# A change to a kernel

A Trainium2 kernel in Tile. Each change is traced through the code before it is run; then its result is given, and at the end why.

## The inputs

From the reference program:

~~~python
kernel_name = 'mk_xattn_seq_d2_seqx_r4_93c8c7'
~~~

The reference program's inputs, by name, type and shape:

~~~text
x: float32 [4, 512, 320]
ctx_768: float32 [4, 1601, 192]
L0_xattn_n1_g: float32 [320]
L0_xattn_n1_b: float32 [320]
L0_xattn_q1: float32 [320, 320]
L0_xattn_k1: float32 [320, 320]
L0_xattn_v1: float32 [320, 320]
L0_xattn_o1_w: float32 [320, 320]
L0_xattn_o1_b: float32 [320]
L0_xattn_n2_g: float32 [320]
L0_xattn_n2_b: float32 [320]
L0_xattn_q2: float32 [320, 320]
L0_xattn_k2: float32 [192, 320]
L0_xattn_v2: float32 [192, 320]
L0_xattn_o2_w: float32 [320, 320]
L0_xattn_o2_b: float32 [320]
L0_xattn_n3_g: float32 [320]
L0_xattn_n3_b: float32 [320]
L0_xattn_ff_w1: float32 [320, 2560]
L0_xattn_ff_b1: float32 [2560]
L0_xattn_ff_w2: float32 [1280, 320]
L0_xattn_ff_b2: float32 [320]
L1_xattn_n1_g: float32 [320]
L1_xattn_n1_b: float32 [320]
L1_xattn_q1: float32 [320, 320]
L1_xattn_k1: float32 [320, 320]
L1_xattn_v1: float32 [320, 320]
L1_xattn_o1_w: float32 [320, 320]
L1_xattn_o1_b: float32 [320]
L1_xattn_n2_g: float32 [320]
L1_xattn_n2_b: float32 [320]
L1_xattn_q2: float32 [320, 320]
L1_xattn_k2: float32 [192, 320]
L1_xattn_v2: float32 [192, 320]
L1_xattn_o2_w: float32 [320, 320]
L1_xattn_o2_b: float32 [320]
L1_xattn_n3_g: float32 [320]
L1_xattn_n3_b: float32 [320]
L1_xattn_ff_w1: float32 [320, 2560]
L1_xattn_ff_b1: float32 [2560]
L1_xattn_ff_w2: float32 [1280, 320]
L1_xattn_ff_b2: float32 [320]
~~~

## The kernel

This version passes the check below. Parts that the changes do not touch are left out, as marked.

~~~python
from collections import deque
from contextlib import ExitStack
import concourse.bass as bass
import concourse.tile as tile
from concourse import mybir
from concourse.masks import make_identity
from concourse._compat import with_exitstack
F32 = mybir.dt.float32
F32R = mybir.dt.float32r
I32 = mybir.dt.int32
AF = mybir.ActivationFunctionType
ALU = mybir.AluOpType
AX = mybir.AxisListType
PSUM = bass.MemoryType.PSUM
B, N, D = 4, 512, 320
S2, CTX = 1601, 192
H, DH = 20, 16
FF = 4 * D
L = 2
EPS = 1e-5
P = 128
NQ = N // P
W = N // 2
G, HG = 5, 4
GD = HG * DH
SLOT = 32
GT = GD // SLOT
VW = DH + 1
NC2 = (S2 + P - 1) // P
DK = [(0, 0, 112), (1, 112, 112), (2, 224, 96)]
CK = [(0, 0, 96), (1, 96, 96)]
KB = CTX // 32
QT = (NC2 - 1) * 32
TAIL = S2 - 4 * QT
PIECE = 140
HALF = (QT + 32) // 2
NHC = FF // P
AHEAD = 8
PARTS = [(0, 2 * HG), (2 * HG, H)]
FK = [(0, 0, P), (1, P, P)]
REST = D - 2 * P
NAMES = (
    "n1_g n1_b q1 k1 v1 o1_w o1_b n2_g n2_b q2 k2 v2 o2_w o2_b n3_g n3_b ff_w1 ff_b1 ff_w2 ff_b2"
).split()
class Pace:
    def __init__(self):
        self.at = {"PE": 0.0, "ACT": 0.0, "DVE": 0.0}
        self.free = [i * 1e-6 for i in range(8)]
        self.ready = [0.0] * 8
        self.bank_of = {}
        self.tiles = {}
        self.mode = None
        self.opens = {}
    def first(self):
        i = min(range(8), key=lambda i: self.free[i])
        assert self.free[i] < 1e8, self.bank_of
        return i
    def give(self, i, t):
        self.bank_of = {n: k for n, k in self.bank_of.items() if k != i}
        self.bank_of[t.tensor.name] = i
        self.opens[i] = self.free[i]
        self.free[i] = 1e9
    def unread(self, t):
        b = self.bank_of[t.tensor.name]
        self.free[b] = self.ready[b]
    def see(self, r):
        i = r.ins
        kind = type(i).__name__
        banks = {self.bank_of.get(x.bass_ap.tensor.name) for x in list(i.ins) + list(i.outs) if hasattr(x, "bass_ap")}
        banks.discard(None)
        sizes = []
        for x in list(i.outs) + list(i.ins):
            if hasattr(x, "bass_ap"):
                n = 1
                for _, k in list(x.ap)[1:]:
                    n *= k
                sizes.append(n)
        if kind == "InstMatmult":
            (b,) = banks
            mode = tuple(i.tile_size or (P, P))
            if mode != self.mode:
                self.at["PE"] = max([self.at["PE"], *self.tiles.values()]) + 0.25
                self.tiles, self.mode = {}, mode
            pos = tuple(i.tile_position or (0, 0))
            self.at["PE"] = max(self.at["PE"], self.opens.get(b, 0.0) + 0.1)
            one = i.ins[0].dtype == F32R
            cost = max(sizes[0] * (1 if one else 4) / 2280, 0.06)
            self.tiles[pos] = max(self.tiles.get(pos, 0.0), self.at["PE"]) + cost
            self.ready[b] = self.tiles[pos]
            return r
        eng = "ACT" if "Activat" in str(i.engine) else "DVE"
        n = max(sizes)
        cost, more, late = (0.112 + n / 1400, 0.16, 0.1) if eng == "ACT" else (0.065 + n / 960, 0.16, 0.17)
        if eng == "DVE" and not banks:
            cost = 0.13 + n / 5900 if "Transpose" in kind else 0.18 + n / 960
        start = max([self.at[eng]] + [self.ready[b] + late for b in banks])
        self.at[eng] = start + cost
        for b in banks:
            self.free[b] = start + cost + more
        return r
def slices(n, k):
    out, at = [], 0
    for i in range(k):
        w = n // k + (i < n % k)
        out.append((at, w))
        at += w
    return out
@with_exitstack
def kernel_body(ctx: ExitStack, tc: tile.TileContext, x, context, ws, out):
    nc = tc.nc
    dma = nc.sync.dma_start
    const = ctx.enter_context(tc.tile_pool(name="const", bufs=1))
    wpool = ctx.enter_context(tc.tile_pool(name="weights", bufs=1))
    one = ctx.enter_context(tc.tile_pool(name="one", bufs=1))
    two = ctx.enter_context(tc.tile_pool(name="two", bufs=2))
    three = ctx.enter_context(tc.tile_pool(name="three", bufs=3))
    dram = ctx.enter_context(tc.tile_pool(name="dram", bufs=1, space=bass.MemoryType.DRAM))
    ps = ctx.enter_context(tc.tile_pool(name="ps", bufs=1, space=PSUM))
    pace_of = Pace()
    see = pace_of.see
    def bank(name, shape=(P, 512)):
        i = pace_of.first()
        t = ps.tile(list(shape), F32, tag=f"bank{i}", name=name)
        pace_of.give(i, t)
        return t
    ctx.enter_context(tc.manual_schedule())
    ident = const.tile([P, P], F32, name="ident")
    make_identity(nc, ident)
    mvs = [const.tile([P, 6, 2], F32, name=f"mv{i}") for i in range(2)]
    for mv in mvs:
        nc.gpsimd.memset(mv[:, NQ:], 1.0)
    columns_of = const.tile([P, NC2 * H * VW + SLOT - VW], F32, name="vals")
    nc.gpsimd.memset(columns_of, 1.0)
    vals = columns_of[:, : NC2 * H * VW].rearrange("p (c h w) -> p c h w", h=H, w=VW)
    nmax = [const.tile([P, (HG + 1) * NQ], F32, name=f"nmax{i}") for i in range(2)]
    for nm in nmax:
        nc.gpsimd.memset(nm[:, HG * NQ :], 0.0)
    kbuf = [const.tile([P, 4 * QT + P], F32, name=f"kT{i}") for i in range(4)]
    qbuf = [const.tile([P, 2, 2, N // 2], F32, name=f"q{i}") for i in range(5)]
    mrows = [const.tile([P, N], F32, name=f"m{i}") for i in range(2)]
    for m in mrows:
        nc.gpsimd.memset(m, 0.0)
    units_of = const.tile([P, P], F32, name="units")
# ... lines 144 to 147 left out
    xrows = [const.tile([P, NQ * D + W3 - D], F32, name=f"x{b}") for b in range(B)]
# ... lines 149 to 152 left out
    def load_x(b):
        src = x[b].rearrange("(c p) d -> p c d", p=P)
        def part(t):
            dma(out=xs[b][:, t], in_=src[:, t])
            loaded[b] = clock["round"] if t == NQ - 1 else 1 << 30
        return [lambda t=t: part(t) for t in range(NQ)]
    wself = wpool.tile([P, 9 * D], F32, name="wself")
    wq1, wk1, wv1 = (wself[:, i * 3 * D : (i + 1) * 3 * D].rearrange("p (k d) -> p k d", d=D) for i in range(3))
    wo = wpool.tile([P, 3, D], F32, name="wo")
    w1 = wpool.tile([P, 2, 2 * FF], F32, name="w1")
# ... lines 163 to 167 left out
    w1r = wpool.tile([P, FF], F32, name="w1r")
    w2 = wpool.tile([P, NHC, D], F32, name="w2")
# ... lines 170 to 177 left out
    own = const.tile([P, 7, N], F32, name="pr")
# ... lines 179 to 185 left out
    def half_place():
        these = outs[at_place["kind"]]
        these.rotate(1)
        return these[0]
    def place():
        these = places[at_place["kind"]]
        at_place["i"] = (at_place["i"] + 1) % len(these)
        return these[at_place["i"]]
    b1 = wpool.tile([P, 2 * NHC], F32, name="b1")
    brow = [wpool.tile([P, D], F32, name=f"brow{i}") for i in range(2)]
    lng = [wpool.tile([P, 3], F32, name=f"lng{i}") for i in range(3)]
    lnb = [wpool.tile([P, 3], F32, name=f"lnb{i}") for i in range(3)]
    loads = deque()
    def now(fs):
        for f in fs:
            f()
    def load_rows(t, w, chunks):
        return [lambda k=k, at=at, n=n: dma(out=t[:n, k, :], in_=w[at : at + n, :]) for k, at, n in chunks]
    def load_columns(t, v, chunks):
        with nc.allow_non_contiguous_dma(reason="a vector's elements go to partitions"):
            for k, at, n in chunks:
                dma(out=t[:n, k : k + 1], in_=v[at : at + n].rearrange("(p o) -> p o", o=1))
    def load_row(t, v):
        dma(out=t, in_=v.rearrange("(o d) -> o d", o=1).to_broadcast([P, D]))
    def load_bias(l, i):
        if i > 2:
            l, i = l + 1, i - 3
        if l < L:
            load_row(brow[(3 * l + i) % 2], ws[l][("o1_b", "o2_b", "ff_b2")[i]])
    def load_norm(l, i):
        for t, v in ((lng[i], ws[l][f"n{i + 1}_g"]), (lnb[i], ws[l][f"n{i + 1}_b"])):
            load_columns(t, v, FK if i == 2 else DK)
            if i == 2:
                for half in range(2):
                    load_columns(t[half * REST :], v, [(2, 2 * P, REST)])
    def load_self(l):
        return [lambda: load_norm(l, 0)] + [
            f for t, n in ((wq1, "q1"), (wk1, "k1"), (wv1, "v1")) for f in load_rows(t, ws[l][n], DK)
        ]
    def load_out(l, name):
        return load_rows(wo, ws[l][name], DK)
    def load_cross(l):
        def quarter(t, n, i):
            dma(out=t[i * 32 : (i + 1) * 32], in_=ws[l][n].rearrange("(k p) d -> p k d", p=32))
        return (
            [lambda: load_norm(l, 1)]
            + load_rows(wq2, ws[l]["q2"], DK)
            + load_rows(wv2, ws[l]["v2"], CK)
            + [lambda t=t, n=n, i=i: quarter(t, n, i) for t, n in ((wk_q, "k2"), (wv_q, "v2")) for i in range(4)]
        )
    def load_ff(l):
        def small():
            load_norm(l, 2)
            with nc.allow_non_contiguous_dma(reason="a vector's elements go to partitions"):
                dma(out=b1, in_=ws[l]["ff_b1"].rearrange("(c p) -> p c", p=P))
        return [small]
    def load_first(l):
        def last_rows(half):
            dma(
                out=w1r[half * REST : (half + 1) * REST, :],
                in_=ws[l]["ff_w1"][2 * P :, half * FF : (half + 1) * FF],
            )
# ... lines 248 to 283 left out
        for kind in ("self", "cross"):
# ... lines 285 to 289 left out
    at = 0
# ... lines 291 to 297 left out
        u.before = attn[i - 1] if i else None
        u.m = (i % (2 * B * G)) % (B * G)
        u.early = u.cross and u.m == 0
# ... lines 301 to 310 left out
    clock = {"round": 0, "credit": 0.0, "lights": 0, "slots": 0, "tiles": None, "beside": True}
    ALIKE = ("project", "early", "proj", "values")
    LIGHT = 0.01
    stage = [0] * B
    start = {"on": True}
    def step_bank(shape, name):
        return bank(name, shape)
    def warm(n):
        ps = step_bank([P, 512], "wps")
        for _ in range(n):
            see(nc.tensor.matmul(ps[:, : 4 * P], lhsT=ident, rhs=fill, start=True, stop=True))
        pace_of.unread(ps)
    def yes():
        return True
    def add(chain, cost, f, due, ready=yes, soon=yes):
        chains[chain].append((cost if isinstance(cost, tuple) else (cost,), due, ready, soon, f))
    def late_by(n):
        if clock["tiles"] is None or sum(chains[n][0][0]) < 0.1:
            return 0
        return 0 if (n in ALIKE) == clock["tiles"] else 3
    def pick(heavy=True):
        heads = [
            (q[0][1] + late_by(n), n)
            for n, q in chains.items()
            if q and (heavy or sum(q[0][0]) < 0.1) and q[0][2]() and q[0][3]() and (q[0][0][0] != LIGHT or clock["lights"] > 0 and (clock["beside"] or q[0][1] <= clock["round"] + 0))
        ]
        return min(heads)[1] if heads else None
    def run(chain):
        costs, _, ready, _, f = chains[chain].popleft()
        assert ready(), chain
        f()
        clock["credit"] -= sum(costs)
    def pace():
        todo = []
        for q in chains.values():
            due = 1 << 30
            for costs, d, *_ in reversed(q):
                due = min(due, d)
                todo.append((due, sum(costs)))
        most = total = 0.0
        for due, cost in sorted(todo):
            total += cost
            most = max(most, total / max(1, due - clock["round"]))
        return most
    def next_cost():
        name = pick()
        return None if name is None else sum(chains[name][0][0])
    def tick():
        clock["round"] += 1
        clock["credit"] = max(-2.0, min(4.0, clock["credit"] + pace()))
    def steps(beside, lights=1):
        tick()
        clock["lights"], clock["slots"] = lights, 4
        clock["tiles"] = True if beside is None else None
        done = 0
        clock["beside"] = beside is not None
        heavy = True
        while True:
            name = pick(heavy)
            if name is None:
                break
            cost = sum(chains[name][0][0])
            if cost >= 0.1:
                share = (2.2, 1.1) if beside else (9.0, 9.0) if beside is False else (0.5, 0.75, 1.5)
                least = cost * share[done] if done < len(share) else 3.0
                if clock["credit"] < (3.0 if beside is False else least):
                    if beside is not None:
                        break
                    heavy = False
                    continue
                done += 1
                clock["beside"] = True
                if clock["tiles"] is not None:
# ... lines 384 to 390 left out
    def until(test, name):
        while not test():
            assert chains[name], name
            run(name)
    def guess_root(var, a=None):
        a, h, y = (
            a if i == 0 and a is not None else two.tile([P, 3, 3], F32, tag=f"root{i}", name=f"root{i}")[:, :, :2]
            for i in range(3)
        )
        z = two.tile([P, 6], F32, tag="root3", name="root3").rearrange("p (a b) -> p a b", b=2)
# ... lines 401 to 404 left out
        ))
        see(nc.vector.tensor_scalar(y.bitcast(I32), z.bitcast(I32), -1, 0x5F3759DF, ALU.mult, ALU.add))
        eng = nc.vector if start["on"] else nc.gpsimd
        eng.tensor_scalar(h, a, -0.5, None, ALU.mult)
        return h, y, z
    def better_root(h, y, z):
        eng = nc.vector if start["on"] else nc.gpsimd
        eng.tensor_tensor(z, y, y, ALU.mult)
        eng.tensor_tensor(z, z, h, ALU.mult)
        if start["on"]:
            eng.scalar_tensor_tensor(y, z, 1.5, y, ALU.add, ALU.mult)
            return
        eng.tensor_scalar(z, z, 1.5, None, ALU.add)
        eng.tensor_tensor(y, y, z, ALU.mult)
    hn_used = []
    readers = []
    def may_overwrite():
        return len(readers) < 2 or readers[-2]()
    def add_norm(l, b, i, put, done, due):
        xb = xs[b]
        s = {}
        def stats(t):
            if t == 0:
                hn_used.append(b)
                mvs.reverse()
                s["mv"] = mvs[0]
            if t == 0:
                s["plain"] = start["on"]
            if s["plain"]:
                st = three.tile([P, 6], F32, tag="st6", name="st6")
                see(nc.vector.bn_stats(st, xb[:, t, :]))
                see(nc.vector.bn_aggr(s["mv"][:, t, :], st))
                return
            if t == 0:
                s["st"] = two.tile([P, NQ, 6], F32, tag="st24", name="st24")
            see(nc.vector.bn_stats(s["st"][:, t, :], xb[:, t, :]))
        def join():
            s["round"] = -1
            if s["plain"]:
                return
            st, mv = s["st"], s["mv"]
            apart = two.tile([P, NQ], F32, tag="apart", name="apart")
            mean, var = mv[:, :NQ, 0], mv[:, :NQ, 1]
            nc.gpsimd.tensor_tensor(apart, st[:, :, 1], st[:, :, 4], ALU.subtract)
            nc.gpsimd.tensor_tensor(mean, st[:, :, 1], st[:, :, 4], ALU.add)
            nc.gpsimd.tensor_tensor(var, st[:, :, 2], st[:, :, 5], ALU.add)
            nc.gpsimd.tensor_tensor(apart, apart, apart, ALU.mult)
            nc.gpsimd.tensor_scalar(mean, mean, 0.5, None, ALU.mult)
            nc.gpsimd.tensor_scalar(apart, apart, 0.25, None, ALU.mult)
            nc.gpsimd.tensor_scalar(var, var, 1.0 / D, None, ALU.mult)
            nc.gpsimd.tensor_tensor(var, var, apart, ALU.add)
            s["a"] = two.tile([P, 3, 3], F32, tag="root0", name="root0")[:, :, :2]
            nc.gpsimd.tensor_scalar(s["a"], mv[:, :, 1], EPS, None, ALU.add)
            s["round"] = clock["round"]
        def root(step):
            if step == 0:
                s["root"] = guess_root(s["mv"][:, :, 1]) if s["plain"] else guess_root(None, s["a"])
                s["rstd"] = [s["root"][1][:, t // 2, t % 2 : t % 2 + 1] for t in range(NQ)]
            for _ in range(step + 1):
                better_root(*s["root"])
            s["round"] = clock["round"]
        first = i < 2 and b == 0 or i == 0 and (b == 1 or l == 0)
        groups_of = DK if i < 2 else FK + [(2, 2 * P, REST)]
        def normalise(t):
            if t == 0:
                s["turned"] = one.tile([P, 11 * NQ * SLOT], F32, tag="hn", name="hn")
            if first:
                to = s["turned"][:, t * D : (t + 1) * D]
            else:
                s["row"] = one.tile([P, D], F32, tag="row", name="row")
                to = s["row"]
            see(nc.vector.tensor_scalar(
                to, xb[:, t, :], s["mv"][:, t, 0:1], s["rstd"][t], ALU.subtract, ALU.mult,
            ))
            if first and not start["on"]:
                nc.gpsimd.tensor_tensor(xb[:, t, :], xb[:, t, :], brow[(3 * l + i) % 2], ALU.add)
            s["round"] = clock["round"]
        def turn_squares(t):
            blocks = s["turned"].rearrange("p (b t r) -> p b t r", t=NQ, r=SLOT)
            for k, at, n in groups_of:
                nb = (n + SLOT - 1) // SLOT
                see(nc.vector.transpose(
                    blocks[:, 4 * k : 4 * k + nb, t, :],
                    s["row"][:, at : at + nb * SLOT].rearrange("p (b r) -> p b r", r=SLOT),
                ))
            nc.gpsimd.tensor_tensor(xb[:, t, :], xb[:, t, :], brow[(3 * l + i) % 2], ALU.add)
            s["round"] = clock["round"]
        def send(j):
            if j == 0:
                s["hT"] = two.tile([P, 3, N], F32, tag="hT", name="hT")
                readers.append(done)
            nk = sum(n > j * SLOT for _, _, n in groups_of)
            for a in range(P // SLOT):
                rows = slice(a * SLOT, (a + 1) * SLOT)
                to = slice(j * SLOT, (j + 1) * SLOT)
                blocks = s["turned"].rearrange("p (b w) -> p b w", w=P)
                dma(out=s["hT"][to, :nk, a * P : (a + 1) * P], in_=blocks[rows, j : j + 4 * nk - 3 : 4, :])
                if i == 2 and j < 2:
                    to = slice(REST + j * SLOT, REST + (j + 1) * SLOT)
                    dma(out=s["hT"][to, 2, a * P : (a + 1) * P], in_=blocks[rows, 8 + j, :])
            if j == 3:
                hn_used.pop()
            s["round"] = clock["round"]
        def scale(k, n):
            n += REST if n == REST else 0
            hT = s["hT"][:n, k, :]
            see(nc.scalar.activation(hT, hT, AF.Identity, bias=lnb[i][:n, k : k + 1], scale=lng[i][:n, k : k + 1]))
            if k == 2:
                put(s["hT"])
        def turn(k, at, n):
            if k == 0:
                s["hT"] = two.tile([P, 3, N], F32, tag="hT", name="hT")
                readers.append(done)
            ps = step_bank([P, N], "hps")
            tokens = ps.rearrange("p (a t r) -> p t a r", t=NQ, r=SLOT)
            for t in range(NQ):
                see(nc.tensor.transpose(tokens[:n, t], s["turned"][:, t * D + at : t * D + at + n], ident))
            if k == 1 and start["on"]:
                see(nc.vector.tensor_scalar(
                    s["hT"][:n, k, :], ps[:n, :],
                    lng[i][:n, k : k + 1], lnb[i][:n, k : k + 1], ALU.mult, ALU.add,
                ))
            else:
                see(nc.scalar.activation(
                    s["hT"][:n, k, :], ps[:n, :], AF.Identity,
                    bias=lnb[i][:n, k : k + 1], scale=lng[i][:n, k : k + 1],
                ))
            if k == 2:
                hn_used.pop()
                put(s["hT"])
        for t in range(NQ):
            add(
                "norm", LIGHT, lambda t=t: stats(t), due - 28 + t,
                (lambda: stage[b] == 3 * l + i and not hn_used and b in loaded) if t == 0 else yes,
                (lambda: b == 0 or clock["round"] >= loaded[b] + 5) if t == 0 else yes,
            )
        add("norm", 0.0, join, due - 24)
        for step in range(2):
            add(
                "norm", 0.0 if step else LIGHT, lambda step=step: root(step), due - 24 + step, yes,
                lambda: clock["round"] > s["round"],
            )
        for t in range(NQ):
            add(
                "norm", LIGHT, lambda t=t: normalise(t), due - 20 + t, yes,
                (lambda: clock["round"] >= s["round"] + 1) if t == 0 else yes,
            )
            if not first:
                add("norm", LIGHT, lambda t=t: turn_squares(t), due - 20 + t)
        if first:
            for k, at, n in groups_of:
                add(
                    "norm", 0.58, lambda k=k, at=at, n=n: turn(k, at, n), due - 6 + 2 * k,
                    may_overwrite if k == 0 else yes, lambda: clock["round"] >= s["round"] + 1,
                )
            return
        for j in range(0, 4, 2):
            add(
                "norm", 0.0, lambda j=j: (send(j), send(j + 1)), due - 15 + j,
                may_overwrite if j == 0 else yes,
                lambda j=j: clock["round"] >= s["round"] + (1 if j == 0 else 0),
            )
        rest = 6 if i < 2 else 20 if b == 0 else 4
        for order, (k, _, n) in enumerate(groups_of):
            add(
                "norm", LIGHT, lambda k=k, n=n: scale(k, n), due - 6 + 2 * order, yes,
                lambda: clock["round"] >= s["round"] + rest,
            )
    CGRP = [(c0, min(2, NC2 - c0)) for c0 in range(0, NC2, 2)]
    ctx_in = {}
    def load_context(b, i):
        c0, n = CGRP[i]
        t = ctx_room[i % 2]
        rows = min(S2, (c0 + n) * P) - c0 * P
        full = rows // P
        if full:
            dma(
                out=t[:, :full, :],
                in_=context[b, c0 * P : (c0 + full) * P, :].rearrange("(c p) d -> p c d", p=P),
            )
        if rows % P:
            see(nc.vector.memset(t[rows % P // SLOT * SLOT :, full, :], 0.0))
            dma(out=t[: rows % P, full, :], in_=context[b, (c0 + full) * P : S2, :])
        ctx_in[b, i] = t, clock["round"]
    saved = [dram.tile([P, KB, QT + 32], F32, name=f"ctxT{b}") for b in range(B)]
    saved_tail = [dram.tile([CK[0][2], 2, TAIL], F32, name=f"tail{b}") for b in range(B)]
    outs_of = [dram.tile([G, P, N], F32, name=f"outs{b}") for b in range(B)]
    one_over = [dram.tile([H, N], F32, name=f"over{b}") for b in range(B)]
    def add_context(l, b, put, due, free):
        s = {}
        def tiles():
            s["cT"] = one.tile([P, KB, QT + 32], F32, tag="ctxT", name="ctxT")
            s["tail"] = one.tile([CK[0][2], 2, TAIL], F32, tag="tail", name="tail")
        def later(n):
            return lambda: clock["round"] >= s["round"] + n
        def load(k):
            if k == 0:
                tiles()
                dma(out=s["tail"], in_=saved_tail[b])
            dma(out=s["cT"][:, k : k + 2, :], in_=saved[b][:, k : k + 2, :])
            s["round"] = clock["round"]
        def save(k):
            dma(out=saved[b][:, k, :], in_=s["cT"][:, k, :])
            s["round"] = clock["round"]
        if l:
            for k in range(0, KB, 2):
                add("context", 0.0, lambda k=k: load(k), due - 14 + k, free if k == 0 else yes, later(2) if k else yes)
            add("context", 0.0, lambda: put(s), due - 2, yes, later(4))
            return
        def turn(i):
            if i == 0:
                tiles()
            c0, n = CGRP[i]
            t, _ = ctx_in.pop((b, i))
            for c in range(n):
                at = (c0 + c) * 32
                see(nc.vector.transpose(s["cT"][:, :, at : at + 32], t[:, c, :]))
            if i + 2 < len(CGRP):
                load_context(b, i + 2)
            if i + 1 == len(CGRP):
                s["last"] = t
        def tail():
            ps = step_bank([P, 2, P], "cps")
            for k, at, w in CK:
                see(nc.tensor.transpose(ps[:w, k, :TAIL], s["last"][:TAIL, 0, at : at + w], ident[:TAIL, :TAIL]))
            w = CK[0][2]
            see(nc.scalar.copy(s["tail"], ps[:w, :, :TAIL]))
            s["round"] = clock["round"]
            put(s)
        for i in range(len(CGRP)):
            add(
                "context", LIGHT, lambda i=i: turn(i), due - 2 * (len(CGRP) - i), free if i == 0 else yes,
                lambda i=i: clock["round"] >= ctx_in[b, i][1] + 4,
            )
        add("context", 0.3, tail, due)
        add("context", 0.0, lambda: dma(out=saved_tail[b], in_=s["tail"]), due, yes, later(2))
        for k in range(KB):
            add("context", 0.0, lambda k=k: save(k), due, yes, later(2))
    def lead(u):
        if u.i == 0:
            return 0
        return units[u.i - (AHEAD - 1 if u.early else 2 if u.m == 0 else 1)].start
    def tiles_of(n):
        return [(f, min(SLOT, n - f)) for f in range(0, n, SLOT)]
    held = {"open": 0}
    def split(x, high):
        eng = nc.vector if start["on"] else nc.gpsimd
        eng.tensor_scalar(high.bitcast(F32R), x, 1.0, None, ALU.mult)
        eng.tensor_tensor(x, x, high, ALU.subtract)
    def rows_of(t, s):
        return t.rearrange("(r s) n -> s r n", s=2)[s]
# ... lines 656 to 658 left out
    def room(kind):
        n = asked[kind] - 2
        return n < 0 or len(sent[kind]) > n and clock["round"] >= sent[kind][n] + 3
    def empty(kind, left):
        while len(groups[kind]) > left:
            g = groups[kind].popleft()
            while g:
                g.popleft()()
    def stages(kind="stage"):
        empty(kind, 1)
        asked[kind] += 1
        if kind == "kstage":
            kstage.reverse()
            return kstage[0]
        if start["on"]:
            t = mine[6 - asked[kind]].rearrange("p (e n) -> p e n", e=2)
        else:
            t = two.tile([P, 2, N // 2], F32, tag="stage", name="stage")
        return [t[:, e] for e in range(2)] + [t]
    def slots_soon(us, fs, name, kind="stage"):
        fs = list(fs)
        done = fs.pop()
        def last():
            done()
            sent[kind].append(clock["round"])
            for u in us:
                setattr(u, name, -9 if start["on"] else clock["round"])
        group = deque(fs + [last])
        groups[kind].append(group)
        for u in us:
            u.slots.append(group)
        if start["on"]:
            empty(kind, 0)
        for _ in tuple(group):
            add("slots", 0.0, lambda: group and group.popleft()(), clock["round"] + 3, yes, ready_at(clock["round"] + 2))
    def ready_at(r):
        return lambda: clock["slots"] > 0 and clock["round"] >= r
    def add_proj(u):
        wq, wk = wq2 if u.cross else wq1, wk1
        chain = "early" if u.early else "proj"
        due = lead(u) - (6 if u.cross else 10)
        keys_due, apart = (
# ... lines 701 to 711 left out
        first = units[u.i - u.g]
        if u.g == 0:
            last = units[u.before.i - u.before.g] if u.before else None
            def free():
                return last is None or last.made["kv" if last.cross else "k"] == G and last.vmade[1] == last.nch
            if u.cross and not u.early:
                add_context(u.l, u.b, lambda s: u.own.update(kv=s["cT"], tail=s["tail"]), keys_due - 3 * apart - 2, free)
            def hold_context():
                until(lambda: "kv" in u.own, "context")
                u.kvT = u.own["kv"]
            def hold():
                until(lambda: "h" in u.own, "norm")
                u.hT = u.own["h"]
                if not u.cross:
                    u.kvT = u.own["h"]
# ... lines 727 to 753 left out
            def move(i):
                queue = (nc.sync, nc.scalar)[i] if start["on"] else nc.sync
                rows = both[i * GD : (i + 1) * GD].rearrange("r e (o n) -> r o (e n)", o=1)
                queue.dma_start(
                    out=u.qbuf[:, i].rearrange("p e n -> p (e n)"),
                    in_=rows.to_broadcast([GD, 2, N]),
                )
# ... lines 761 to 778 left out
            def move(i):
                queue = (nc.sync, nc.scalar)[i] if start["on"] else nc.sync
                queue.dma_start(
                    out=u.kT[:, u.k0 + i * w : u.k0 + (i + 1) * w],
                    in_=both[i * GD : (i + 1) * GD],
                )
# ... lines 785 to 815 left out
            def move(v, at, n, where, tail):
                part = both[where : where + GD, :, :, :n]
                if tail:
                    to = v.kT[:, 4 * QT :].rearrange("p (a w) -> p a w", a=4)
                    dma(out=to, in_=part[:, :, :, QT - at :])
                    return
                full = v.kT[:, : 4 * QT].rearrange("p (a w) -> p a w", a=4)
                w = min(n, QT - at)
                dma(out=full[:, :, at : at + w], in_=part[:, :, :, :w])
# ... lines 825 to 834 left out
        def unread():
            return u.n < 4 or u.early or attn[u.n - 4].scored == attn[u.n - 4].nch
        def free():
            return all(v.other is None or v.other.scored == v.other.nch for v in mates or [u])
        def add_queries():
            if u.g == 0 and u.cross:
                add(chain, 0.0, hold, due - 4, yes, lambda: "h" in u.own)
            for part in range(parts):
                add(chain, (0.05 + 0.427 / parts,) * 3, lambda part=part: queries(part), units[u.i - 4].start if u.early else due - 2, unread)
# ... lines 844 to 897 left out
            def free(c, user=user):
                return u.kvT is not None and (user is None or user.valued > min(c, user.nch - 1))
# ... lines 900 to 909 left out
    def max_pairs(u):
        full = u.nkeys // 512
        rest = u.nkeys - full * 512
# ... lines 913 to 915 left out
        u.pm = two.tile([P, NQ, HG, ns], F32, tag="pm", name="pm") if ns > 1 else None
        def passes(heads, outs, t, keys):
            def one_pass(e):
                for j, out in zip(heads, outs):
                    rows = slice(j * SLOT, (j + 1) * SLOT)
                    see(nc.tensor.matmul(
                        out,
                        lhsT=u.q[rows, t // 2, e, t % 2 * P : (t % 2 + 1) * P].bitcast(F32R),
                        rhs=u.kT[rows, keys].bitcast(F32R),
                        start=(e == 0),
                        stop=(e == 1),
                    ))
            return [lambda e=e: one_pass(e) for e in range(2)]
        def full_two(heads, t, s):
            pss = [bank("sps") for _ in heads]
            if ns == 1:
                to = u.nm.rearrange("p (j t) -> p j t", t=NQ)[:, :, t]
            else:
                to = u.pm[:, t, :, s]
            def reduce():
                for j, ps in zip(heads, pss):
                    see(nc.vector.tensor_reduce(to[:, j : j + 1], ps, AX.X, ALU.max, negate=(ns == 1)))
            keys = slice(u.k0 + s * 512, u.k0 + (s + 1) * 512)
            return passes(heads, pss, t, keys), reduce
# ... lines 940 to 949 left out
            def reduce():
                for j, ps in zip(heads, pss):
                    see(nc.vector.tensor_reduce(
                        u.pm[:, :, j, full], ps[:, : NQ * w].rearrange("p (t w) -> p t w", w=w), AX.X, ALU.max
                    ))
# ... lines 955 to 963 left out
    def max_reduce(u):
        if u.pm is not None:
            see(nc.vector.tensor_reduce(
                u.nm.rearrange("p (j t) -> p t j", t=NQ), u.pm, AX.X, ALU.max, negate=True
            ))
    def max_end(u):
        room = two.tile([P, SLOT + 2 * NQ], F32, tag="nm2", name="nm2")
        both = room[:, :SLOT]
        turned = two.tile([P, SLOT], F32, tag="turned", name="turned")
# ... lines 973 to 978 left out
        to = u.mrow.rearrange("(n s) (t i r) -> s i n t r", s=DH, t=NQ, r=SLOT)[0]
# ... lines 980 to 982 left out
    def add_finish(u):
        now = clock["round"]
        def turn():
            dma(out=outs_of[u.b][u.g], in_=u.o)
            if u.g == G - 1:
                divide()
        def divide():
            s = {"round": clock["round"]}
            room = one.tile([P, N], F32, tag="oturn", name="oturn")
            w = N // 4
            rows = outs_of[u.b].rearrange("g (j s) n -> (g j) s n", s=SLOT)
            def then(n, f, cost=0.0, ready=yes):
                def g():
                    f()
                    s["round"] = clock["round"]
                add("over", cost, g, now - 20, ready, lambda: clock["round"] >= s["round"] + n)
            def load(k, at, n):
                if k == 0:
                    held["open"] += 1
                    s["aT"] = one.tile([P, 3, N], F32, tag="aT", name="aT")
                dma(out=s["aT"][:n, k, :], in_=rows[at // DH : (at + n) // DH, :DH, :])
            def times(k, n):
                nc.gpsimd.tensor_tensor(s["aT"][:n, k, :], s["aT"][:n, k, :], room[:n], ALU.mult)
            def spread(k, at, n):
                dma(
                    out=room[:n],
                    in_=one_over[u.b][at // DH : (at + n) // DH].rearrange("h (o n) -> h o n", o=1).to_broadcast(
                        [n // DH, DH, N]
                    ),
                )
# ... lines 1013 to 1036 left out
        def end(aT):
            now = clock["round"]
            apart = (u.nch, u.nch // 2) if u.m < B * G - 1 else (1, 0)
            for t in range(NQ):
                for part in range(2):
                    add(
                        "project", (0.317,) * 3, lambda t=t, part=part: project(aT, t, part),
                        now + 6 + apart[0] * t + apart[1] * part, yes, lambda: clock["round"] >= now + 3,
                    )
            add("project", 0.0, done, now + 6 + u.nch * NQ)
        def done():
            held["open"] -= 1
            after(u)
        add("divide", 0.0, turn, now - 20, yes, lambda: clock["round"] >= now + 3)
    late = []
    def flush():
        for f in late:
            f()
        late.clear()
    def round_of(scores, maxima, turn=False):
        todo = [f() for f in scores] + [f() for f in maxima]
        order = []
        for k, (passes, _) in enumerate(todo):
            at = 2 if turn and k >= len(scores) else 0
            for f in passes:
                order.append((at, k, len(order), f))
                at += 1 if len(passes) == 8 or len(passes) == 5 and f is not passes[-1] else 2
        for *_, f in sorted(order, key=lambda x: x[:3]):
            f()
        for _, then in todo:
            then()
    def main(u, give, nxt):
# ... lines 1069 to 1071 left out
        def score(n, j):
            h, cs = u.parts[n]
            r = min(P, u.nkeys - cs[0] * P)
            rows = slice(j * SLOT, (j + 1) * SLOT)
            st = bank("st")
            if h is None:
                rhs = [u.q[rows, :, e] for e in range(2)]
                less = u.mrow[rows, :]
                to = [st[:r, :]]
                whole = st[:r, :]
            else:
                rhs = [u.q[rows, h, e] for e in range(2)]
                less = u.mrow[rows, h * W : (h + 1) * W].rearrange("p (o n) -> p o n", o=1).to_broadcast([SLOT, 2, W])
                to = [st[:r, i * W : (i + 1) * W] for i in range(2)]
                whole = st[:r, :].rearrange("p (o n) -> p o n", o=2)
            def product(e, i):
                at = u.k0 + u.cols[cs[i]]
                see(nc.tensor.matmul(
                    to[i], lhsT=u.kT[rows, at : at + r].bitcast(F32R), rhs=rhs[e].bitcast(F32R), start=(e == 0 and i == 0), stop=False
                ))
            def less_maximum():
                see(nc.tensor.matmul(
                    whole,
                    lhsT=units_of[rows, :r].bitcast(F32R),
                    rhs=less.bitcast(F32R),
                    start=False,
                    stop=True,
                ))
            def exponential():
                p = place()
                see(nc.scalar.activation(p[:r], st[:r], AF.Exp))
                pr[n, j] = p
            return [lambda e=e, i=i: product(e, i) for e in range(2) for i in range(len(cs))] + [less_maximum], exponential
        last = nxt is None or nxt.kind == "ff"
        def values(n):
            h, cs = u.parts[n]
# ... lines 1108 to 1113 left out
            for i, c in enumerate(cs):
                for j in range(HG):
                    head = (c * H + u.g * HG + j) * VW
                    see(nc.tensor.matmul(
                        ps[j * SLOT : (j + 1) * SLOT, :w],
                        lhsT=columns_of[:r, head : head + SLOT],
# ... lines 1120 to 1127 left out
            if n == 0:
                u.o = three.tile([P, N], F32, tag="o", name="o")
            to, ps = u.o[:, at : at + w], ps[:, :w]
            if cs[0] == 0:
                see((nc.vector.tensor_copy if last else nc.scalar.copy)(to, ps))
            elif last:
                see(nc.vector.tensor_tensor(to, ps, to, ALU.add))
            else:
                vo = place() if h is None else half_place()
                see(nc.scalar.copy(vo, ps))
                nc.gpsimd.tensor_tensor(to, to, vo, ALU.add)
            if n == len(u.parts) - 1:
                add_finish(u)
        for c in range(u.nch):
# ... lines 1142 to 1152 left out
            u.scored = c + 1
            if extra:
                round_of([], extra[0])
            flush()
            late.append(lambda c=c: values(c))
            steps(None, 1 if extra or c == u.nch - 1 else 3)
            for i, e in enumerate(extra[1:]):
                if i and next_cost() is not None:
                    run(pick())
                round_of([], e)
            if not last and c == u.nch - 3:
                max_reduce(nxt)
                max_end(nxt)
            if loads:
                loads.popleft()()
    ff_read = []
    norms = deque(u for u in units if u.g == 0)
    def add_norms(i):
        while norms and norms[0].i <= i + ((2 if norms[0].b else 4) if norms[0].kind == "ff" else AHEAD + 1 if norms[0].early else 6):
            u = norms.popleft()
            if u.kind == "ff":
                add_norm(u.l, u.b, 2, lambda t, u=u: setattr(u, "hT", t), lambda u=u: u in ff_read, u.start - (4 if u.b else 50))
            else:
                def done(u=u):
                    return u.made["q"] == G and (u.cross or u.made["k"] == G and u.vmade[1] == u.nch)
                due = lead(u) - 10
                add_norm(u.l, u.b, int(u.cross), lambda t, u=u: u.own.update(h=t), done, due)
    def ff_main(u, give, nxt):
        done = 0
        def beside(room, n):
            nonlocal done
            if room:
                for extra in give(done, True)[1]:
                    round_of([], extra)
            done += n
            if done == u.steps - 1 and nxt is not None and nxt.kind != "ff":
                max_reduce(nxt)
                max_end(nxt)
            steps(True)
            for _ in range(n - 1):
                steps(False)
        hc = one.tile([P, 5, N], F32, tag="ctxT", name="hid")
        hid = [hc[:, i, :] for i in range(5)]
        def full(c, pss, ahead):
            for i, ps in enumerate(pss):
                for k, at, n in FK:
                    see(nc.tensor.matmul(
                        ps,
                        lhsT=w1[:, k, i * FF + c * P : i * FF + (c + 1) * P],
                        rhs=u.hT[:, k, :].rearrange("p (a t r) -> p t a r", t=NQ, r=SLOT),
                        start=ahead and k == 0,
                        stop=not ahead and k == 1,
                    ))
        def rests(c, pss, ahead):
            for e in range(2):
                for i, ps in enumerate(pss[e]):
                    rows = slice(i * REST, (i + 1) * REST)
                    see(nc.tensor.matmul(
                        ps,
                        lhsT=w1r[rows, (c + e) * P : (c + e + 1) * P],
                        rhs=u.hT[rows, 2, :].rearrange("p (a t r) -> p t a r", t=NQ, r=SLOT),
                        start=ahead,
                        stop=not ahead,
                    ))
        def gate(c, pss):
            gl = mine[5 + c % 2]
            see(nc.scalar.activation(gl, pss[1], AF.Gelu, bias=b1[:, NHC + c : NHC + c + 1]))
            if c >= len(hid):
                hid.append(mine[c - 5])
            see(nc.vector.scalar_tensor_tensor(hid[c], pss[0], b1[:, c : c + 1], gl, ALU.add, ALU.mult))
        def banks():
            return [[bank("fps"), bank("fps")] for e in range(2)]
        pss = None
        for c in range(0, NHC, 2):
# ... lines 1227 to 1230 left out
            for e in range(2):
                if e or ahead:
                    beside(ahead and not e, 2)
                full(c + e, pss[e], not ahead)
# ... lines 1235 to 1240 left out
            for e in range(2):
                gate(c + e, these[e])
        ff_read.append(u)
        for t in range(NQ):
            ps = bank("yps")
            for c in range(NHC):
                see(nc.tensor.matmul(
                    ps[:, :D],
                    lhsT=hid[c][:, t * P : (t + 1) * P],
# ... lines 1250 to 1254 left out
            if u.l == L - 1:
                dma(out=out[u.b, t * P : (t + 1) * P, :], in_=xs[u.b][:, t, :])
            beside(True, 1)
        after(u)
    EARLY = 7
    def before(u):
        if u.kind == "cross" and u.g == 1 and u.b + 1 < B or u.kind == "self" and u.m == EARLY - 2:
            b = u.b + 1 if u.cross else 0
            if u.l == 0:
                load_context(b, 0)
                load_context(b, 1)
        if u.kind == "ff" and u.b == 0 and u.l + 1 < L:
            loads.extend(load_self(u.l + 1))
        if u.kind == "cross" and u.m == B * G - 1:
            loads.extend(load_first(u.l))
        if u.kind == "self" and u.m == EARLY:
            add_context(u.l, 0, lambda s: units[u.i - u.m + B * G].own.update(kv=s["cT"], tail=s["tail"]), u.start + 36, yes)
    def after(u):
        stage[u.b] += 1
        if u.b == B - 1:
            load_bias(u.l, ("self", "cross", "ff").index(u.kind) + 2)
            if u.kind == "self":
                loads.extend(load_out(u.l, "o2_w"))
            if u.kind == "cross" and u.l + 1 < L:
                loads.extend(load_out(u.l + 1, "o1_w"))
            if u.l + 1 < L:
                if u.kind == "ff":
                    loads.extend(load_cross(u.l + 1))
                    loads.extend(load_ff(u.l + 1))
    def left(v):
        return sum(map(len, v.pairs))
    def at_hand(v):
        return not (v.qwhen is None or v.kwhen is None) and clock["round"] >= max(v.qwhen, v.kwhen) + 3
    def at_once(v):
        chain = "early" if v.early else "proj"
        until(lambda: v.q is not None and v.keyed, chain)
        for group in v.slots:
            while group:
                group.popleft()()
# ... lines 1294 to 1355 left out
    first = units[0]
    first.pairs = max_pairs(first)
# ... lines 1358 to 1372 left out
    for _ in range(4):
# ... lines 1374 to 1393 left out
_INS = ["x", "ctx_768"] + [f"L{l}_xattn_{n}" for l in range(L) for n in NAMES]
def kernel(**inputs):
# ... lines 1396 to 1402 left out
    for name in _INS:
        a = _np.ascontiguousarray(inputs[name])
        arrays[f"in_{name}_dram"] = a
        args[name] = nc.dram_tensor(
            f"in_{name}_dram", a.shape, _mybir.dt.from_np(a.dtype), kind="ExternalInput"
        ).ap()
    y = nc.dram_tensor("out_0_dram", (B, N, D), F32, kind="ExternalOutput").ap()
# ... lines 1410 to 1415 left out
~~~

## The check

Each version is built for the chip and then run in the instruction-level simulator with its race detector on. The run must end, and the outputs must be finite and agree with the reference within bounds. A version can fail by a data race, a semaphore race, a deadlock, NaN or inf, wrong values, a read of memory that it has not written, or a refusal by the build. The simulator fills memory that was never written with NaN and refuses most reads of bytes that still belong to an earlier tile. Tile gives a tile its slot at its first write; tiles of one tag take their slots in the order in which the code first writes them, while other ready work may be reordered; a deadlock over slots is found when the kernel is built.

## Change 1, to the kernel above

~~~diff
--- before.py
+++ after.py
@@ -463,7 +463,7 @@
             for _ in range(step + 1):
                 better_root(*s["root"])
             s["round"] = clock["round"]
-        first = i < 2 and b == 0 or i == 0 and (b == 1 or l == 0)
+        first = not (i == 2 and b == 1 or i == 0 and b == 0 and l > 0)
         groups_of = DK if i < 2 else FK + [(2, 2 * P, REST)]
         def normalise(t):
             if t == 0:
@@ -489,21 +489,24 @@
                 ))
             nc.gpsimd.tensor_tensor(xb[:, t, :], xb[:, t, :], brow[(3 * l + i) % 2], ALU.add)
             s["round"] = clock["round"]
-        def send(j):
-            if j == 0:
-                s["hT"] = two.tile([P, 3, N], F32, tag="hT", name="hT")
-                readers.append(done)
-            nk = sum(n > j * SLOT for _, _, n in groups_of)
+        def send():
+            to = columns[b].rearrange("b p a w -> a p b w")
+            blocks = s["turned"].rearrange("p (b w) -> p b w", w=P)
+            nb = 11 if i < 2 else 10
             for a in range(P // SLOT):
-                rows = slice(a * SLOT, (a + 1) * SLOT)
-                to = slice(j * SLOT, (j + 1) * SLOT)
-                blocks = s["turned"].rearrange("p (b w) -> p b w", w=P)
-                dma(out=s["hT"][to, :nk, a * P : (a + 1) * P], in_=blocks[rows, j : j + 4 * nk - 3 : 4, :])
-                if i == 2 and j < 2:
-                    to = slice(REST + j * SLOT, REST + (j + 1) * SLOT)
-                    dma(out=s["hT"][to, 2, a * P : (a + 1) * P], in_=blocks[rows, 8 + j, :])
-            if j == 3:
-                hn_used.pop()
+                dma(out=to[a, :, :nb, :], in_=blocks[a * SLOT : (a + 1) * SLOT, :nb, :])
+            hn_used.pop()
+            s["round"] = clock["round"]
+        def receive():
+            s["hT"] = two.tile([P, 3, N], F32, tag="hT", name="hT")
+            readers.append(done)
+            rows = columns[b].rearrange("b p a w -> (b p) (a w)")
+            dma(out=s["hT"][:, :2, :], in_=rows[: 2 * P].rearrange("(k p) w -> p k w", p=P))
+            if i < 2:
+                dma(out=s["hT"][: 3 * SLOT, 2, :], in_=rows[2 * P : 2 * P + 3 * SLOT])
+            else:
+                for to in range(0, 2 * REST, REST):
+                    dma(out=s["hT"][to : to + REST, 2, :], in_=rows[2 * P : 2 * P + REST])
             s["round"] = clock["round"]
         def scale(k, n):
             n += REST if n == REST else 0
@@ -558,17 +561,12 @@
                     may_overwrite if k == 0 else yes, lambda: clock["round"] >= s["round"] + 1,
                 )
             return
-        for j in range(0, 4, 2):
-            add(
-                "norm", 0.0, lambda j=j: (send(j), send(j + 1)), due - 15 + j,
-                may_overwrite if j == 0 else yes,
-                lambda j=j: clock["round"] >= s["round"] + (1 if j == 0 else 0),
-            )
-        rest = 6 if i < 2 else 20 if b == 0 else 4
+        add("norm", 0.0, send, due - 15, yes, lambda: clock["round"] >= s["round"] + 1)
+        add("norm", 0.0, receive, due - 14, may_overwrite, lambda: clock["round"] >= s["round"] + 2)
         for order, (k, _, n) in enumerate(groups_of):
             add(
                 "norm", LIGHT, lambda k=k, n=n: scale(k, n), due - 6 + 2 * order, yes,
-                lambda: clock["round"] >= s["round"] + rest,
+                lambda: clock["round"] >= s["round"] + 3,
             )
     CGRP = [(c0, min(2, NC2 - c0)) for c0 in range(0, NC2, 2)]
     ctx_in = {}
@@ -589,6 +587,7 @@
     saved = [dram.tile([P, KB, QT + 32], F32, name=f"ctxT{b}") for b in range(B)]
     saved_tail = [dram.tile([CK[0][2], 2, TAIL], F32, name=f"tail{b}") for b in range(B)]
     outs_of = [dram.tile([G, P, N], F32, name=f"outs{b}") for b in range(B)]
+    columns = [dram.tile([12, SLOT, P // SLOT, P], F32, name=f"columns{b}") for b in range(B)]
     one_over = [dram.tile([H, N], F32, name=f"over{b}") for b in range(B)]
     def add_context(l, b, put, due, free):
         s = {}
@@ -1168,10 +1167,10 @@
     ff_read = []
     norms = deque(u for u in units if u.g == 0)
     def add_norms(i):
-        while norms and norms[0].i <= i + ((2 if norms[0].b else 4) if norms[0].kind == "ff" else AHEAD + 1 if norms[0].early else 6):
+        while norms and norms[0].i <= i + (2 if norms[0].kind == "ff" else AHEAD + 1 if norms[0].early else 6):
             u = norms.popleft()
             if u.kind == "ff":
-                add_norm(u.l, u.b, 2, lambda t, u=u: setattr(u, "hT", t), lambda u=u: u in ff_read, u.start - (4 if u.b else 50))
+                add_norm(u.l, u.b, 2, lambda t, u=u: setattr(u, "hT", t), lambda u=u: u in ff_read, u.start - 4)
             else:
                 def done(u=u):
                     return u.made["q"] == G and (u.cross or u.made["k"] == G and u.vmade[1] == u.nch)
~~~

### Trace

1. The hunks, in order.
   - `first` becomes `not (i == 2 and b == 1 or i == 0 and b == 0 and l > 0)`. It selects the TensorE path (`turn`) or the block-transpose path (`turn_squares`, `send`, `scale`).
   - `send(j)` is replaced by `send()`, which writes `columns[b]` in DRAM, and `receive()`, which allocates `hT` and fills it from `columns[b]`.
   - The `add("norm", ...)` calls for send are replaced by one send and one receive, and `scale` waits 3 rounds.
   - `columns` is a new DRAM tile per batch, [12, 32, 4, 128].
   - `add_norms` and its ff call use look-ahead 2 and due `u.start - 4` for every batch.

2. `first` by hand. Before: i=2 gave False for every b, since both alternatives need i < 2 or i == 0. After:
   - i=2, b=0: the bracket is False, so `first` is True.
   - i=2, b=1: False.
   - i=2, b=2 and b=3: True.
   - i=1: True for every b and l.
   - i=0: False only for b=0 with l=1.

   So the feed-forward norm now enters `turn` for three of the four batches, which it never did before.

3. Are the DRAM shapes of `send` legal? `columns[b]` as "b p a w -> a p b w" is [4, 32, 12, 128], and `to[a, :, :nb, :]` is [32, nb, 128]. `s["turned"]` has 11 * 4 * 32 = 1408 columns, so `blocks` is [128, 11, 128] and the source is [32, nb, 128]. The shapes match. For i < 2, `DK` gives 4 + 4 + 3 = 11 blocks at offsets 0, 4, 8; for i=2, `FK` plus the rest gives 4 + 4 + 2 = 10. All `nb` blocks sent were written by `turn_squares`. Closed.

4. Does `receive` fill every row that is read on this path? `rows` is [384, 512]. The first copy takes rows 0 to 255 into k = 0, 1 on all 128 partitions. For i=0 the third part is rows 256 to 351, 96 partitions, equal to the 96 of `DK[2]`. For i=2 the loop has `to` = 0 and 64 and puts rows 256 to 319 in both halves, 128 partitions in all. `scale` raises n from 64 to 128 for that chunk, so both halves are scaled. The two users of this path, i=2 with b=1 and i=0 with b=0, l=1, are fully served.

5. Can the load from `columns[b]` pass the store? The Trainium skill states that two DMAs on one engine are not ordered and that a completion semaphore must be waited on. Both accesses name the same Tile-managed DRAM tile, and Tile tracks read-after-write through tile accesses and places the wait. `saved` and `outs_of` are handled alike, but the closing fact is the tracking itself. A later `send` for the same b is tracked as write-after-read. Closed.

6. Now `turn` for i=2. Its `groups_of` is `FK + [(2, 2 * P, REST)]`, that is (0, 0, 128), (1, 128, 128), (2, 256, 64). At k=0 the tile is taken: `s["hT"] = two.tile([P, 3, N], ...)`, a new tile with tag "hT". The writes are:
   - k=0: `s["hT"][:128, 0, :]`.
   - k=1: `s["hT"][:128, 1, :]`.
   - k=2: `s["hT"][:64, 2, :]`, because `n` is 64 and `turn` has no line like `n += REST if n == REST else 0`.

   Then `put(s["hT"])` hands the tile to the unit through `setattr(u, "hT", t)`. The PSUM side agrees: `tokens[:64, t]` is written by the transposes and `ps[:64, :]` is read.

7. Who reads partitions 64 to 127 of `hT[:, 2, :]`? In `rests`, `for i, ps in enumerate(pss[e])` with `rows = slice(i * REST, (i + 1) * REST)` and `rhs=u.hT[rows, 2, :]`. `banks()` gives two banks per e, so i is 0 and 1. At i=0 the rows are 0 to 63, written. At i=1 the rows are 64 to 127, the gate half that pairs with `w1r[64:128]`. That half was formerly supplied by the second DMA of `send` for i == 2, and by `receive` now, but only where `first` is False.

8. Could another line fill those rows? `scale` is not queued: the `if first:` branch ends in `return`. `receive` and `send` are queued after that return, so neither runs. `load_norm` duplicates gamma and beta into rows 64 to 127 of `lng[2]` and `lnb[2]`, which are other tiles. `turn` is printed whole, and the diff does not touch it. Parts of `ff_main` are left out, among them lines around the calls of `full` and `rests`; the printed `rests` body reads the rows at once, and no printed line writes `u.hT` in `ff_main`. The suspicion stays open and becomes the finding.

9. What lies in those bytes? The two "hT" slots held self and cross tiles earlier. Those norms write at most 96 partitions of chunk 2 (`DK[2]` has 96). For the first ff, l=0 and b=0, partitions 64 to 95 still belong to an earlier `hT`, and partitions 96 to 127 of chunk 2 have not been written by any printed line, so they hold the NaN fill. The matmul reads both sets in one operand. The simulator refuses such a read of bytes that belong to an earlier tile, so the refusal comes at that operand, before a NaN from it can spread into `gate` or the output.

10. Does anything stop the build earlier? The `hn` bytes used by `turn` are 4 * 320 = 1280 columns of 1408. The PSUM transposes stay inside one bank of 512 fp32. `hn_used.pop()` runs once, at k=2, matching the append in `stats`. `may_overwrite` gates k=0, as it gated the old j=0. `receive` holds the same gate before its allocation and appends `done` once. No cyclic wait appears in the printed lines; the hidden driver's asserts cannot be judged.

11. Look-ahead and due: b=0's ff norm moves from 4 units ahead to 2. Its readiness still asks `stage[b] == 3 * l + i`, which does not loosen, so no early read of `xs` follows. The bias add into `xb` in `normalise` uses `brow[(3 * l + i) % 2]`, the same index as `turn_squares`. Each token tile gets the add once. Closed.

12. Weighing. The DRAM round trip is sound on the printed lines. The one fault is certain on every schedule: for i=2 with b = 0, 2, 3, `turn` writes 64 of the 128 partitions of chunk 2 and `rests` reads all 128. It is met at the first feed-forward unit. A NaN outcome is the neighbouring possibility, but the earlier tile's bytes in the same operand make a refused read the forecast.

Verdict before the run: it reads memory that it has not written, or goes out of bounds (chance of passing: 4 in 100).

### Result

The version read memory that it had not written, or went out of bounds.

~~~text
RuntimeError: Attempt to read data for sbuf tensor hT_24999 (id: 333) accessed memory that's potentially conflicting with
  - hT_14780 (line 519, id: 255)
~~~

## Trying a fix

Steps 6 to 9 found it: the read of hT_24999 is the feed-forward operand that includes chunk 2's rows 64 to 127, and hT_14780 is the earlier tile on those bytes. A repair must supply the second copy; `turn` is where `first` sends this norm.

~~~diff
--- before.py
+++ after.py
@@ -534,4 +534,6 @@
                 ))
             if k == 2:
+                if i == 2:
+                    dma(out=s["hT"][n : 2 * n, k, :], in_=s["hT"][:n, k, :])
                 hn_used.pop()
                 put(s["hT"])
~~~

The copy takes the 64 normalised and scaled rows to partitions 64 to 127 before the tile is handed over, in the token order that `rests` expects. Tile orders it after the activation and before the matmuls. No space or PSUM bank is added. The remaining risk is a fault in the hidden driver or in the new look-ahead, which the first failure could have masked; it weighs less than the direct cure. Chance of passing: 85 in 100.

The patched version passed the check.

The run confirms that the added copy removes the refused read and that nothing behind it fails the check; the patched version was not run on a chip. The patch cures the fault: `rests` now reads written values. Its price is one DMA of 64 partitions by 512 columns for each feed-forward norm through `turn`, on which the gate half's matmuls must wait. Excluding i == 2 from `first` was another place, at the cost of part of the change.

## Why change 1 failed

The rule, for most reads and for a matmul operand such as this one, is that an instruction may read only bytes that were written under the tile it names; a slot's earlier tile does not lend its bytes to such a read. It comes from the stated check on reads.

In the passing kernel i == 2 never had `first` True, and `send` wrote the second copy of the last 64 features.

On a chip (not run) the matmul would multiply stale contents by `w1r[64:128]`, giving wrong gate values: harm follows from the code.

The trace in hindsight. Steps 6 and 7 decided it.

Step 9 holds for the unit it names, the first feed-forward one: the layer-0 self and cross norms all go through `turn` with `DK`, so the printed writers of an `hT` tile fill 96 partitions of chunk 2. A later feed-forward `hT` from the b = 1 path writes all 128 partitions of its slot, so the NaN fill need not hold for later units.

The result settles step 8's doubt: no left-out line filled those rows. Steps 8 and 10 rested partly on unseen lines. The check states that such a read is refused; that the refusal comes before a NaN was step 9's inference, and the result agrees with it. The patched version passed with the DRAM round trip and the new look-ahead in place, which bears out steps 3 to 5 and 11 as far as this check reaches.

To carry over. When a change to a path selector sends a new case through an existing branch, compare the partitions that branch writes with those the case's consumer reads, including duplicates that only the old branch made.
